# CIN tower: embedding features split into three bf16 parts, turned and replicated by bf16 matmuls, with the staging pipeline rearranged around a new PSUM stage

A Trainium2 kernel in raw Bass, reviewed for correctness before it was run.

## The reference

~~~python
import numpy as np
import jax
import jax.numpy as jnp
def _softmax(x, axis=-1):
    return jax.nn.softmax(x, axis=axis)
def _gelu(x):
    return jax.nn.gelu(x, approximate=True)
def _silu(x):
    return jax.nn.silu(x)
def _sigmoid(x):
    return jax.nn.sigmoid(x)
def _layernorm(x, axis=-1, eps=1e-05):
    m = jnp.mean(x, axis=axis, keepdims=True)
    v = jnp.var(x, axis=axis, keepdims=True)
    return (x - m) / jnp.sqrt(v + eps)
def _scatter_add(tgt, idx, src, axis=0):
    return tgt.at[idx].add(src)
def _segment_sum(src, seg, n):
    return jax.ops.segment_sum(src, seg, n)
kernel_name = 'mk_dlrm_tower_d1_rec_r8_c673d0'
def setup_inputs(seed: int=0):
    np.random.seed(seed)
    _w = jnp.asarray
    def _rec_inputs():
        import jax
        import jax.numpy as jnp
        _tk = jax.random.key(seed)
        dense_ctx = jax.random.normal(jax.random.fold_in(_tk, 190), (1024, 16), jnp.float32)
        ids = jnp.stack([jax.random.randint(jax.random.fold_in(_tk, 200 + f), (1024,), 0, v, jnp.int32) for f, v in enumerate([1250, 125000, 1000, 1000, 1250, 1000, 1250, 1000, 1250, 1250, 1250, 12500, 125000, 1250, 1250, 1000, 12500, 1250, 1250, 125000, 1000, 1250, 1000, 12500, 1000, 1000, 1250, 1250, 12500, 1000, 1000, 12500])], axis=1)
        tbl_0 = 0.05 * jax.random.normal(jax.random.fold_in(_tk, 500 + 0), (1250, 64), jnp.float32)
        tbl_1 = 0.05 * jax.random.normal(jax.random.fold_in(_tk, 500 + 1), (125000, 64), jnp.float32)
        tbl_2 = 0.05 * jax.random.normal(jax.random.fold_in(_tk, 500 + 2), (1000, 64), jnp.float32)
        tbl_3 = 0.05 * jax.random.normal(jax.random.fold_in(_tk, 500 + 3), (1000, 64), jnp.float32)
        tbl_4 = 0.05 * jax.random.normal(jax.random.fold_in(_tk, 500 + 4), (1250, 64), jnp.float32)
        tbl_5 = 0.05 * jax.random.normal(jax.random.fold_in(_tk, 500 + 5), (1000, 64), jnp.float32)
        tbl_6 = 0.05 * jax.random.normal(jax.random.fold_in(_tk, 500 + 6), (1250, 64), jnp.float32)
        tbl_7 = 0.05 * jax.random.normal(jax.random.fold_in(_tk, 500 + 7), (1000, 64), jnp.float32)
        tbl_8 = 0.05 * jax.random.normal(jax.random.fold_in(_tk, 500 + 8), (1250, 64), jnp.float32)
        tbl_9 = 0.05 * jax.random.normal(jax.random.fold_in(_tk, 500 + 9), (1250, 64), jnp.float32)
        tbl_10 = 0.05 * jax.random.normal(jax.random.fold_in(_tk, 500 + 10), (1250, 64), jnp.float32)
        tbl_11 = 0.05 * jax.random.normal(jax.random.fold_in(_tk, 500 + 11), (12500, 64), jnp.float32)
        tbl_12 = 0.05 * jax.random.normal(jax.random.fold_in(_tk, 500 + 12), (125000, 64), jnp.float32)
        tbl_13 = 0.05 * jax.random.normal(jax.random.fold_in(_tk, 500 + 13), (1250, 64), jnp.float32)
        tbl_14 = 0.05 * jax.random.normal(jax.random.fold_in(_tk, 500 + 14), (1250, 64), jnp.float32)
        tbl_15 = 0.05 * jax.random.normal(jax.random.fold_in(_tk, 500 + 15), (1000, 64), jnp.float32)
        tbl_16 = 0.05 * jax.random.normal(jax.random.fold_in(_tk, 500 + 16), (12500, 64), jnp.float32)
        tbl_17 = 0.05 * jax.random.normal(jax.random.fold_in(_tk, 500 + 17), (1250, 64), jnp.float32)
        tbl_18 = 0.05 * jax.random.normal(jax.random.fold_in(_tk, 500 + 18), (1250, 64), jnp.float32)
        tbl_19 = 0.05 * jax.random.normal(jax.random.fold_in(_tk, 500 + 19), (125000, 64), jnp.float32)
        tbl_20 = 0.05 * jax.random.normal(jax.random.fold_in(_tk, 500 + 20), (1000, 64), jnp.float32)
        tbl_21 = 0.05 * jax.random.normal(jax.random.fold_in(_tk, 500 + 21), (1250, 64), jnp.float32)
        tbl_22 = 0.05 * jax.random.normal(jax.random.fold_in(_tk, 500 + 22), (1000, 64), jnp.float32)
        tbl_23 = 0.05 * jax.random.normal(jax.random.fold_in(_tk, 500 + 23), (12500, 64), jnp.float32)
        tbl_24 = 0.05 * jax.random.normal(jax.random.fold_in(_tk, 500 + 24), (1000, 64), jnp.float32)
        tbl_25 = 0.05 * jax.random.normal(jax.random.fold_in(_tk, 500 + 25), (1000, 64), jnp.float32)
        tbl_26 = 0.05 * jax.random.normal(jax.random.fold_in(_tk, 500 + 26), (1250, 64), jnp.float32)
        tbl_27 = 0.05 * jax.random.normal(jax.random.fold_in(_tk, 500 + 27), (1250, 64), jnp.float32)
        tbl_28 = 0.05 * jax.random.normal(jax.random.fold_in(_tk, 500 + 28), (12500, 64), jnp.float32)
        tbl_29 = 0.05 * jax.random.normal(jax.random.fold_in(_tk, 500 + 29), (1000, 64), jnp.float32)
        tbl_30 = 0.05 * jax.random.normal(jax.random.fold_in(_tk, 500 + 30), (1000, 64), jnp.float32)
        tbl_31 = 0.05 * jax.random.normal(jax.random.fold_in(_tk, 500 + 31), (12500, 64), jnp.float32)
        _rk = jax.random.fold_in(_tk, 7)
        W_top1 = 0.0693375 * jax.random.normal(jax.random.fold_in(_tk, 801), (208, 512), jnp.float32)
        W_top2 = 0.0441942 * jax.random.normal(jax.random.fold_in(_tk, 802), (512, 256), jnp.float32)
        W_top3 = 0.0625 * jax.random.normal(jax.random.fold_in(_tk, 803), (256, 1), jnp.float32)
        b_top1 = jnp.zeros((512,), jnp.float32)
        b_top2 = jnp.zeros((256,), jnp.float32)
        return (dense_ctx, ids, tbl_0, tbl_1, tbl_2, tbl_3, tbl_4, tbl_5, tbl_6, tbl_7, tbl_8, tbl_9, tbl_10, tbl_11, tbl_12, tbl_13, tbl_14, tbl_15, tbl_16, tbl_17, tbl_18, tbl_19, tbl_20, tbl_21, tbl_22, tbl_23, tbl_24, tbl_25, tbl_26, tbl_27, tbl_28, tbl_29, tbl_30, tbl_31, W_top1, b_top1, W_top2, b_top2, W_top3)
    dense_ctx, ids, tbl_0, tbl_1, tbl_2, tbl_3, tbl_4, tbl_5, tbl_6, tbl_7, tbl_8, tbl_9, tbl_10, tbl_11, tbl_12, tbl_13, tbl_14, tbl_15, tbl_16, tbl_17, tbl_18, tbl_19, tbl_20, tbl_21, tbl_22, tbl_23, tbl_24, tbl_25, tbl_26, tbl_27, tbl_28, tbl_29, tbl_30, tbl_31, W_top1, b_top1, W_top2, b_top2, W_top3 = _rec_inputs()
    def _L0_rec_setup():
        import jax, jax.numpy as jnp
        import numpy as np
        B, F, D = (256, 32, 64)
        LAYER_SIZE = (128, 128)
        def _cin_layer(h, x0, W, b):
            bsz, H, d = h.shape
            M = x0.shape[1]
            z = jnp.einsum('bhd,bmd->bhmd', h, x0).reshape(bsz, H * M, d)
            out = jnp.einsum('bcd,oc->bod', z, W) + b[None, :, None]
            return jax.nn.relu(out)
        key = jax.random.key(seed)
        k1, k2, k3 = jax.random.split(key, 3)
        inputs = jax.random.normal(k1, (B, F, D), dtype=jnp.float32)
        W0 = jax.random.normal(k2, (LAYER_SIZE[0], F * F), dtype=jnp.float32) * 0.03
        b0 = jnp.zeros((LAYER_SIZE[0],), dtype=jnp.float32)
        W1 = jax.random.normal(k3, (LAYER_SIZE[1], LAYER_SIZE[0] // 2 * F), dtype=jnp.float32) * 0.03
        b1 = jnp.zeros((LAYER_SIZE[1],), dtype=jnp.float32)
        return {'inputs': inputs, 'W0': W0, 'b0': b0, 'W1': W1, 'b1': b1}
    _L0_rec_all = _L0_rec_setup()
    _L0_rec_in = {k: v for k, v in _L0_rec_all.items() if k in ('W0', 'b0', 'W1', 'b1')}
    del _L0_rec_all
    return {'dense_ctx': dense_ctx, 'ids': ids, 'tbl_0': tbl_0, 'tbl_1': tbl_1, 'tbl_2': tbl_2, 'tbl_3': tbl_3, 'tbl_4': tbl_4, 'tbl_5': tbl_5, 'tbl_6': tbl_6, 'tbl_7': tbl_7, 'tbl_8': tbl_8, 'tbl_9': tbl_9, 'tbl_10': tbl_10, 'tbl_11': tbl_11, 'tbl_12': tbl_12, 'tbl_13': tbl_13, 'tbl_14': tbl_14, 'tbl_15': tbl_15, 'tbl_16': tbl_16, 'tbl_17': tbl_17, 'tbl_18': tbl_18, 'tbl_19': tbl_19, 'tbl_20': tbl_20, 'tbl_21': tbl_21, 'tbl_22': tbl_22, 'tbl_23': tbl_23, 'tbl_24': tbl_24, 'tbl_25': tbl_25, 'tbl_26': tbl_26, 'tbl_27': tbl_27, 'tbl_28': tbl_28, 'tbl_29': tbl_29, 'tbl_30': tbl_30, 'tbl_31': tbl_31, 'W_top1': W_top1, 'b_top1': b_top1, 'W_top2': W_top2, 'b_top2': b_top2, 'W_top3': W_top3, 'L0_rec_W0': _L0_rec_in['W0'], 'L0_rec_b0': _L0_rec_in['b0'], 'L0_rec_W1': _L0_rec_in['W1'], 'L0_rec_b1': _L0_rec_in['b1']}
def reference(dense_ctx, ids, tbl_0, tbl_1, tbl_2, tbl_3, tbl_4, tbl_5, tbl_6, tbl_7, tbl_8, tbl_9, tbl_10, tbl_11, tbl_12, tbl_13, tbl_14, tbl_15, tbl_16, tbl_17, tbl_18, tbl_19, tbl_20, tbl_21, tbl_22, tbl_23, tbl_24, tbl_25, tbl_26, tbl_27, tbl_28, tbl_29, tbl_30, tbl_31, W_top1, b_top1, W_top2, b_top2, W_top3, L0_rec_W0, L0_rec_b0, L0_rec_W1, L0_rec_b1):
    import jax
    import jax.numpy as jnp
    def _L0_rec_ref(inputs, W0, b0, W1, b1):
        import jax, jax.numpy as jnp
        import numpy as np
        B, F, D = (256, 32, 64)
        LAYER_SIZE = (128, 128)
        def _cin_layer(h, x0, W, b):
            bsz, H, d = h.shape
            M = x0.shape[1]
            z = jnp.einsum('bhd,bmd->bhmd', h, x0).reshape(bsz, H * M, d)
            out = jnp.einsum('bcd,oc->bod', z, W) + b[None, :, None]
            return jax.nn.relu(out)
        out0 = _cin_layer(inputs, inputs, W0, b0)
        half = LAYER_SIZE[0] // 2
        next_hidden = out0[:, :half, :]
        direct0 = out0[:, half:, :]
        direct1 = _cin_layer(next_hidden, inputs, W1, b1)
        result = jnp.concatenate([direct0, direct1], axis=1)
        return jnp.sum(result, axis=-1)
    e = jnp.stack([tbl_0[ids[:, 0]], tbl_1[ids[:, 1]], tbl_2[ids[:, 2]], tbl_3[ids[:, 3]], tbl_4[ids[:, 4]], tbl_5[ids[:, 5]], tbl_6[ids[:, 6]], tbl_7[ids[:, 7]], tbl_8[ids[:, 8]], tbl_9[ids[:, 9]], tbl_10[ids[:, 10]], tbl_11[ids[:, 11]], tbl_12[ids[:, 12]], tbl_13[ids[:, 13]], tbl_14[ids[:, 14]], tbl_15[ids[:, 15]], tbl_16[ids[:, 16]], tbl_17[ids[:, 17]], tbl_18[ids[:, 18]], tbl_19[ids[:, 19]], tbl_20[ids[:, 20]], tbl_21[ids[:, 21]], tbl_22[ids[:, 22]], tbl_23[ids[:, 23]], tbl_24[ids[:, 24]], tbl_25[ids[:, 25]], tbl_26[ids[:, 26]], tbl_27[ids[:, 27]], tbl_28[ids[:, 28]], tbl_29[ids[:, 29]], tbl_30[ids[:, 30]], tbl_31[ids[:, 31]]], axis=1)
    z = _L0_rec_ref(e, L0_rec_W0, L0_rec_b0, L0_rec_W1, L0_rec_b1)
    z = z.reshape(z.shape[0], -1)
    h = jnp.concatenate([z, dense_ctx], axis=1)
    h = jnp.maximum(h @ W_top1 + b_top1, 0.0)
    h = jnp.maximum(h @ W_top2 + b_top2, 0.0)
    y = h @ W_top3
    return y
_drawn_inputs = setup_inputs
def setup_inputs(seed=0):
    import zlib
    import numpy as np
    out = dict(_drawn_inputs(seed))
    spreads = {'b_top1': (0.0, 2.0),
     'b_top2': (0.0, 2.0),
     'L0_rec_b0': (0.0, 0.1),
     'L0_rec_b1': (0.0, 0.584)}
    factors = {'tbl_0': 8.0,
     'tbl_1': 8.0,
     'tbl_2': 8.0,
     'tbl_3': 8.0,
     'tbl_4': 8.0,
     'tbl_5': 8.0,
     'tbl_6': 8.0,
     'tbl_7': 8.0,
     'tbl_8': 8.0,
     'tbl_9': 8.0,
     'tbl_10': 8.0,
     'tbl_11': 8.0,
     'tbl_12': 8.0,
     'tbl_13': 8.0,
     'tbl_14': 8.0,
     'tbl_15': 8.0,
     'tbl_16': 8.0,
     'tbl_17': 8.0,
     'tbl_18': 8.0,
     'tbl_19': 8.0,
     'tbl_20': 8.0,
     'tbl_21': 8.0,
     'tbl_22': 8.0,
     'tbl_23': 8.0,
     'tbl_24': 8.0,
     'tbl_25': 8.0,
     'tbl_26': 8.0,
     'tbl_27': 8.0,
     'tbl_28': 8.0,
     'tbl_29': 8.0,
     'tbl_30': 8.0,
     'tbl_31': 8.0,
     'L0_rec_W0': 8.0,
     'L0_rec_W1': 7.734,
     'dense_ctx': 8.0}
    for name, (base, spread) in spreads.items():
        noise = np.random.default_rng([zlib.crc32(name.encode()), seed]).standard_normal(out[name].shape)
        drawn = base * np.exp(spread * noise) if base else spread * noise
        out[name] = jnp.asarray(drawn.astype(out[name].dtype))
    for name, factor in factors.items():
        out[name] = (out[name] * factor).astype(out[name].dtype)
    return out
~~~

## The kernel before

This version passed the check below.

~~~python
import numpy as np
import concourse.bass as bass
import concourse.mybir as mybir
from contextlib import ExitStack
def cin_tower_program(nc, ids, ident, w0_fwd, w0_rev, w1, b0, b1, dense, wt1a, wt1b, bt1, wt2, bt2,
                      wt3, tables, y):
    fp32 = mybir.dt.float32
    ALU = mybir.AluOpType
    ACT = mybir.ActivationFunctionType
    AX = mybir.AxisListType
    P = 128
    Q = 32
    F = len(tables)
    D = tables[0].shape[1]
    B = y.shape[0]
    G = B // P
    ND = 4
    N = ND * P
    BPG = D // ND
    T = G * BPG
    NR = F // 4
    RT = NR + 1
    CHUNKS = [(0, 2), (2, 4), (4, 6), (6, 8), (8, 9)]
    NC = len(CHUNKS)
    Z0 = NR // 2 + 1
    Z1 = 2 * NR
    ZH = Z1 // 2
    ZT = Z0 + Z1
    NZ = 7
    SL = 8 * F
    ES = F + 24
    HID = 64
    J1 = wt1a.shape[1] // P
    J2 = wt2.shape[2] // P
    GATHERED = 16 * F
    with ExitStack() as ctx:
        def sb(name, shape, dt=fp32):
            return ctx.enter_context(nc.sbuf_tensor(name, shape, dt))
        def sem(name):
            return ctx.enter_context(nc.semaphore(name))
        ids_sb = sb("ids_sb", [P, G * F], mybir.dt.int32)
        ident_sb = sb("ident_sb", [P, P])
        w0_sb = sb("w0_sb", [P, Z0, P])
        w0r_sb = sb("w0r_sb", [P, Z0 - 2, P])
        w1_sb = sb("w1_sb", [P, Z1, P])
        b0_sb = sb("b0_sb", [P, 1])
        b1_sb = sb("b1_sb", [P, 1])
        wt1a_sb = sb("wt1a_sb", [P, J1 * P])
        wt1b_sb = sb("wt1b_sb", [P, J1 * P])
        bt1_sb = sb("bt1_sb", [P, J1])
        wt2_sb = sb("wt2_sb", [P, J1, J2 * P])
        bt2_sb = sb("bt2_sb", [P, J2])
        wt3_sb = sb("wt3_sb", [P, J2])
        emb = sb("emb", [P, ES, 2, D])
        stage = sb("stage", [P, 2, ND, SL])
        feat = sb("feat", [P, 2, RT, N])
        prod = sb("prod", [P, NZ, N])
        hid = sb("hid", [P, 2, 2, N])
        rel0 = sb("rel0", [P, 2, N])
        rel1 = sb("rel1", [P, 2, N])
        acc0 = sb("acc0", [P, G * N])
        acc1 = sb("acc1", [P, G * N])
        top_a = sb("top_a", [P, B])
        top_b = sb("top_b", [P, B])
        h1 = sb("h1", [P, J1, B])
        h2 = sb("h2", [P, J2, B])
        y_sb = sb("y_sb", [1, B])
        turn = [ctx.enter_context(nc.psum_tensor(f"turn{i}", [P, 2 * N], fp32)) for i in range(2)]
        out0 = [ctx.enter_context(nc.psum_tensor(f"out0_{i}", [P, N], fp32)) for i in range(2)]
        out1 = [ctx.enter_context(nc.psum_tensor(f"out1_{i}", [P, N], fp32)) for i in range(2)]
        banks = [turn[0][:, 0:N], turn[0][:, N:2 * N], turn[1][:, 0:N], turn[1][:, N:2 * N],
                 out0[0][:, :], out0[1][:, :], out1[0][:, :], out1[1][:, :]]
        ids_loaded = sem("ids_loaded")
        gathered = sem("gathered")
        doubled = sem("doubled")
        ident_loaded = sem("ident_loaded")
        w0_loaded = sem("w0_loaded")
        w0_summed = sem("w0_summed")
        w1_loaded = sem("w1_loaded")
        bias_loaded = sem("bias_loaded")
        top_loaded = sem("top_loaded")
        acc_cleared = sem("acc_cleared")
        staged = sem("staged")
        turned = sem("turned")
        feat_ready = sem("feat_ready")
        prod_ready = sem("prod_ready")
        prod_used = sem("prod_used")
        hid_ready = sem("hid_ready")
        rel0_ready = sem("rel0_ready")
        rel1_ready = sem("rel1_ready")
        pooled0 = sem("pooled0")
        pooled1 = sem("pooled1")
        folded = sem("folded")
        top_sum = sem("top_sum")
        top_act = sem("top_act")
        stored = sem("stored")
        def wait(eng, semaphore, value):
            if not isinstance(value, int) or value > 0:
                eng.wait_ge(semaphore, value)
        def products_before(t):
            return Z0 + ZT * t
        def layer0_done(t):
            return products_before(t) - ZH if not (isinstance(t, int) and t == 0) else Z0
        def layer1_done(t):
            return products_before(t + 1) - (Z0 if is_last(t) else 0)
        def steps(eng, step):
            step(0, 0)
            step(1, 1)
            with eng.Fori(1, T // 2 - 1) as pair:
                step(pair * 2, 0)
                step(pair * 2 + 1, 1)
            step(T - 2, 0)
            step(T - 1, 1)
        def is_last(t):
            return isinstance(t, int) and t == T - 1
        block = ctx.enter_context(nc.Block())
        @block.sync
        def _(sp):
            sp.dma_start(ids_sb[:, :], ids).then_inc(ids_loaded, 16)
            sp.dma_start(ident_sb[:, :], ident).then_inc(ident_loaded, 16)
            sp.dma_start(w0_sb[:, :, :], w0_fwd).then_inc(w0_loaded, 16)
            sp.dma_start(w0r_sb[:, :, :], w0_rev).then_inc(w0_loaded, 16)
            sp.dma_start(b0_sb[:, :], b0).then_inc(bias_loaded, 16)
            sp.dma_start(b1_sb[:, :], b1).then_inc(bias_loaded, 16)
            sp.dma_start(w1_sb[:, :, :], w1).then_inc(w1_loaded, 16)
            sp.dma_start(top_a[0:HID, :], dense).then_inc(top_loaded, 16)
            sp.dma_start(wt1a_sb[:, :], wt1a).then_inc(top_loaded, 16)
            sp.dma_start(wt1b_sb[:, :], wt1b).then_inc(top_loaded, 16)
            sp.dma_start(bt1_sb[:, :], bt1).then_inc(top_loaded, 16)
            sp.dma_start(wt2_sb[:, :, :], wt2).then_inc(top_loaded, 16)
            sp.dma_start(bt2_sb[:, :], bt2).then_inc(top_loaded, 16)
            sp.dma_start(wt3_sb[:, :], wt3).then_inc(top_loaded, 16)
            sp.wait_ge(top_act, 2 * J1 + 2 * J2 + 2)
            sp.dma_start(y.rearrange("b a -> a b"), y_sb[:, :]).then_inc(stored, 16)
            sp.wait_ge(stored, 16)
        @block.gpsimd
        def _(pool):
            def gather(g, par):
                for f in range(F):
                    nc.gpsimd.indirect_dma_start(
                        emb[:, f, par, :], None, tables[f],
                        bass.IndirectOffsetOnAxis(ap=ids_sb[:, g * F + f:g * F + f + 1], axis=0)).then_inc(gathered, 16)
                pool.wait_ge(gathered, GATHERED * (g + 1))
                nc.gpsimd.tensor_copy(emb[:, F:ES, par, :], emb[:, 0:ES - F, par, :]).then_inc(doubled, 1)
            pool.wait_ge(ids_loaded, 16)
            gather(0, 0)
            nc.gpsimd.memset(acc0[:, :], 0.0).then_inc(acc_cleared, 1)
            nc.gpsimd.memset(acc1[:, :], 0.0).then_inc(acc_cleared, 1)
            gather(1, 1)
            for g in range(2, G):
                pool.wait_ge(staged, BPG * (g - 1))
                gather(g, g % 2)
        @block.scalar
        def _(act):
            def stage_block(t, par):
                wait(act, doubled, t // BPG + 1)
                wait(act, turned, NC * (t - 1))
                for turn8, lo in ((8, 0), (0, SL // 2)):
                    src = bass.AP(emb, (t & (2 * BPG - 1)) * ND,
                                  [[ES * 2 * D, P], [1, ND], [turn8 * 2 * D, 4], [2 * D, F]])
                    dst = stage[:, par, :, lo:lo + SL // 2].rearrange("p d (c f) -> p d c f", f=F)
                    last = nc.scalar.activation(dst, src, ACT.Copy)
                last.then_inc(staged, 1)
            def copy_chunk(t, par, c):
                lo, hi = CHUNKS[c]
                n = (NC * par + c) % 2
                wait(act, turned, NC * t + c + 1)
                nc.scalar.activation(feat[:, par, lo:hi, :],
                                     turn[n][:, 0:(hi - lo) * N].rearrange("p (r n) -> p r n", n=N),
                                     ACT.Copy).then_inc(feat_ready, 1)
            def relu0(t, par):
                wait(act, prod_used, layer0_done(t))
                for q in (0, 2):
                    last = nc.scalar.activation(hid[Q * q:Q * q + HID, par, 0, :], out0[par][0:HID, :],
                                                ACT.Relu, bias=b0_sb[0:HID, :])
                last.then_inc(hid_ready, 1)
                for q in range(4):
                    h = (q + 1) % 2
                    last = nc.scalar.activation(hid[Q * q:Q * q + Q, par, 1, :], out0[par][Q * h:Q * h + Q, :],
                                                ACT.Relu, bias=b0_sb[Q * h:Q * h + Q, :])
                last.then_inc(hid_ready, 1)
                wait(act, pooled0, t - 1)
                nc.scalar.activation(rel0[HID:P, par, :], out0[par][HID:P, :], ACT.Relu,
                                     bias=b0_sb[HID:P, :]).then_inc(rel0_ready, 1)
            def relu1(t, par):
                wait(act, prod_used, layer1_done(t))
                wait(act, pooled1, t - 1)
                nc.scalar.activation(rel1[:, par, :], out1[par][:, :], ACT.Relu,
                                     bias=b1_sb[:, :]).then_inc(rel1_ready, 1)
            stage_block(0, 0)
            stage_block(1, 1)
            for c in range(NC):
                copy_chunk(0, 0, c)
            act.wait_ge(bias_loaded, 32)
            relu0(0, 0)
            def step(t, par):
                if not is_last(t):
                    wait(act, prod_ready, products_before(t))
                    copy_chunk(t + 1, 1 - par, 0)
                    copy_chunk(t + 1, 1 - par, 1)
                if not (isinstance(t, int) and t == 0):
                    relu1(t - 1, 1 - par)
                if not is_last(t):
                    for c in range(2, NC):
                        copy_chunk(t + 1, 1 - par, c)
                    relu0(t + 1, 1 - par)
                if not (isinstance(t, int) and t >= T - 2):
                    stage_block(t + 2, par)
            steps(act, step)
            relu1(T - 1, 1)
            act.wait_ge(top_loaded, 16 * 7)
            for half in range(2):
                for j in range(J1):
                    act.wait_ge(top_sum, half * J1 + j + 1)
                    nc.scalar.activation(h1[:, j, half * N:half * N + N], banks[half * J1 + j], ACT.Relu,
                                         bias=bt1_sb[:, j:j + 1]).then_inc(top_act, 1)
            for half in range(2):
                for j in range(J2):
                    act.wait_ge(top_sum, 2 * J1 + half * J2 + j + 1)
                    nc.scalar.activation(h2[:, j, half * N:half * N + N], banks[half * J2 + j], ACT.Relu,
                                         bias=bt2_sb[:, j:j + 1]).then_inc(top_act, 1)
            for half in range(2):
                act.wait_ge(top_sum, 2 * J1 + 2 * J2 + half + 1)
                nc.scalar.activation(y_sb[:, half * N:half * N + N], banks[4 + half][0:1, :], ACT.Copy)\
                    .then_inc(top_act, 1)
        @block.vector
        def _(dve):
            def next_slot(n, slot):
                wait(dve, prod_used, n - NZ + 1)
                return prod[:, slot, :]
            def products0(t, par, n, slot):
                for k in range(Z0):
                    wait(dve, feat_ready, NC * t + (k + 1) // 2 + 1)
                    z = next_slot(n + k, (slot + k) % NZ)
                    nc.vector.tensor_tensor(z, feat[:, par, 0, :], feat[:, par, 1 + k, :],
                                            op=ALU.mult).then_inc(prod_ready, 1)
            def products1(t, par, way, n, slot):
                wait(dve, hid_ready, 2 * t + way + 1)
                if way == 0:
                    wait(dve, feat_ready, NC * (t + 1))
                for k in range(NR):
                    z = next_slot(n + k, (slot + k) % NZ)
                    nc.vector.tensor_tensor(z, hid[:, par, way, :], feat[:, par, 1 + k, :],
                                            op=ALU.mult).then_inc(prod_ready, 1)
            def pool0(t, par):
                wait(dve, rel0_ready, t + 1)
                wait(dve, pooled0, t)
                a = acc0[HID:P, bass.ds((t // BPG) * N, N)]
                nc.vector.tensor_tensor(a, a, rel0[HID:P, par, :], op=ALU.add).then_inc(pooled0, 1)
            def pool1(t, par):
                wait(dve, rel1_ready, t + 1)
                wait(dve, pooled1, t)
                a = acc1[:, bass.ds((t // BPG) * N, N)]
                nc.vector.tensor_tensor(a, a, rel1[:, par, :], op=ALU.add).then_inc(pooled1, 1)
            dve.wait_ge(w0_loaded, 32)
            nc.vector.tensor_tensor(w0_sb[:, 1:Z0 - 1, :], w0_sb[:, 1:Z0 - 1, :], w0r_sb[:, :, :], op=ALU.add)\
                .then_inc(w0_summed, 1)
            products0(0, 0, 0, 0)
            dve.wait_ge(acc_cleared, 2)
            def step(t, par):
                n = products_before(t)
                slot = (Z0 + ZT * par) % NZ
                products1(t, par, 0, n, slot)
                pool0(t, par)
                if not is_last(t):
                    products0(t + 1, 1 - par, n + ZH, (slot + ZH) % NZ)
                    n, slot = n + Z0, slot + Z0
                if not (isinstance(t, int) and t == 0):
                    pool1(t - 1, 1 - par)
                products1(t, par, 1, n + ZH, (slot + ZH) % NZ)
            steps(dve, step)
            pool1(T - 1, 1)
            dve.wait_ge(top_loaded, 16 * 7)
            dve.wait_ge(pooled0, T)
            dve.wait_ge(pooled1, T)
            HG = G // 2
            for half in range(2):
                cols = slice(half * HG * N, (half + 1) * HG * N)
                for acc, top, lo in ((acc0, top_a, HID), (acc1, top_b, 0)):
                    nc.vector.tensor_reduce(
                        top[lo:P, half * N:half * N + N].rearrange("p (g b) -> p g b", b=P),
                        acc[lo:P, cols].rearrange("p (g d b) -> p g b d", d=ND, b=P),
                        axis=AX.X, op=ALU.add).then_inc(folded, 1)
        @block.tensor
        def _(pe):
            def turn_chunk(t, par, c):
                lo, hi = CHUNKS[c]
                n = (NC * par + c) % 2
                if c == 0:
                    wait(pe, staged, t + 1)
                wait(pe, feat_ready, NC * t + c - 1)
                for r in range(lo, hi):
                    for d in range(ND):
                        slot = r - 1 if r else SL // 2
                        features = stage[:, par, d, slot:slot + P]
                        at = (r - lo) * N + d * P
                        last = nc.tensor.matmul(turn[n][:, at:at + P], features, ident_sb[:, :],
                                                start=True, stop=True, is_transpose=True)
                last.then_inc(turned, 1)
            def layer0(t, par, n, slot):
                wait(pe, rel0_ready, t - 1)
                for k in range(Z0):
                    wait(pe, prod_ready, n + k + 1)
                    last = nc.tensor.matmul(out0[par][:, :], w0_sb[:, k, :],
                                            prod[:, (slot + k) % NZ, :],
                                            start=(k == 0), stop=(k == Z0 - 1))
                    last.then_inc(prod_used, 1)
            def layer1(t, par, k, n, slot):
                if k == 0:
                    wait(pe, rel1_ready, t - 1)
                wait(pe, prod_ready, n + 1)
                nc.tensor.matmul(out1[par][:, :], w1_sb[:, k, :], prod[:, slot % NZ, :],
                                 start=(k == 0), stop=(k == Z1 - 1)).then_inc(prod_used, 1)
            pe.wait_ge(ident_loaded, 16)
            for c in range(NC):
                turn_chunk(0, 0, c)
            pe.wait_ge(w0_summed, 1)
            layer0(0, 0, 0, 0)
            pe.wait_ge(w1_loaded, 16)
            def step(t, par):
                n = products_before(t)
                slot = (Z0 + ZT * par) % NZ
                for k in range(ZH):
                    if k < NC and not is_last(t):
                        turn_chunk(t + 1, 1 - par, k)
                    layer1(t, par, k, n + k, slot + k)
                if not is_last(t):
                    layer0(t + 1, 1 - par, n + ZH, (slot + ZH) % NZ)
                    n, slot = n + Z0, slot + Z0
                for k in range(ZH, Z1):
                    layer1(t, par, k, n + k, slot + k)
            steps(pe, step)
            pe.wait_ge(top_loaded, 16 * 7)
            pe.wait_ge(rel1_ready, T)
            for half in range(2):
                cols = slice(half * N, half * N + N)
                pe.wait_ge(folded, 2 * half + 2)
                for j in range(J1):
                    bank = banks[half * J1 + j]
                    nc.tensor.matmul(bank, wt1a_sb[:, j * P:j * P + P], top_a[:, cols], start=True, stop=False)
                    nc.tensor.matmul(bank, wt1b_sb[:, j * P:j * P + P], top_b[:, cols], start=False, stop=True)\
                        .then_inc(top_sum, 1)
            for half in range(2):
                cols = slice(half * N, half * N + N)
                pe.wait_ge(top_act, (half + 1) * J1)
                for j in range(J2):
                    for i in range(J1):
                        last = nc.tensor.matmul(banks[half * J2 + j], wt2_sb[:, i, j * P:j * P + P], h1[:, i, cols],
                                                start=(i == 0), stop=(i == J1 - 1))
                    last.then_inc(top_sum, 1)
            for half in range(2):
                cols = slice(half * N, half * N + N)
                pe.wait_ge(top_act, 2 * J1 + (half + 1) * J2)
                for i in range(J2):
                    last = nc.tensor.matmul(banks[4 + half][0:1, :], wt3_sb[:, i:i + 1], h2[:, i, cols],
                                            start=(i == 0), stop=(i == J2 - 1))
                last.then_inc(top_sum, 1)
def kernel(**inputs):
    import concourse.bacc as _bacc
    from concourse.bass_utils import run_bass_kernel_spmd as _run
    P, F = 128, 32
    x = {k: np.asarray(v) for k, v in inputs.items()}
    B = x["ids"].shape[0]
    G = B // P
    f = np.arange(F)
    def partner(k, q):
        return (f + k + 8 * q + 8 * (f + k >= F)) % F
    w0 = x["L0_rec_W0"].reshape(P, F, F)
    fwd = np.zeros((P, 5, P), np.float32)
    rev = np.zeros((P, 3, P), np.float32)
    w1s = x["L0_rec_W1"].reshape(P, 2, F, F)
    w1 = np.zeros((P, 16, P), np.float32)
    for q in range(4):
        rows = slice(F * q, F * q + F)
        for k in range(8):
            if k < 5:
                fwd[rows, k, :] = w0[:, f, partner(k, q)].T
            if 0 < k < 4:
                rev[rows, k - 1, :] = w0[:, partner(k, q), f].T
            for way in range(2):
                w1[rows, way * 8 + k, :] = w1s[:, (q + way) % 2, f, partner(k, q)].T
    wt1 = x["W_top1"]
    nd = x["dense_ctx"].shape[1]
    wt1a = np.zeros((P, wt1.shape[1]), np.float32)
    wt1a[0:nd] = wt1[192:192 + nd]
    wt1a[64:128] = wt1[0:64]
    dense = np.zeros((64, B), np.float32)
    dense[0:nd] = x["dense_ctx"].T
    arrays = {
        "ids": x["ids"].reshape(G, P, F).transpose(1, 0, 2).reshape(P, G * F),
        "ident": np.eye(P, dtype=np.float32),
        "w0_fwd": fwd, "w0_rev": rev, "w1": w1,
        "b0": x["L0_rec_b0"].reshape(P, 1), "b1": x["L0_rec_b1"].reshape(P, 1),
        "dense": dense, "wt1a": wt1a, "wt1b": wt1[64:192],
        "bt1": x["b_top1"].reshape(4, P).T,
        "wt2": x["W_top2"].reshape(4, P, 256).transpose(1, 0, 2),
        "bt2": x["b_top2"].reshape(2, P).T,
        "wt3": x["W_top3"].reshape(2, P).T,
    }
    names = list(arrays)
    for i in range(F):
        arrays[f"tbl_{i}"] = x[f"tbl_{i}"]
    nc = _bacc.Bacc("TRN2", target_bir_lowering=False, num_devices=1)
    aps, feed = {}, {}
    for name, a in arrays.items():
        a = np.ascontiguousarray(a)
        feed[f"in_{name}_dram"] = a
        aps[name] = nc.dram_tensor(f"in_{name}_dram", a.shape, mybir.dt.from_np(a.dtype), kind="ExternalInput").ap()
    y = nc.dram_tensor("out_0_dram", (B, 1), mybir.dt.float32, kind="ExternalOutput").ap()
    cin_tower_program(nc, *[aps[n] for n in names], [aps[f"tbl_{i}"] for i in range(F)], y)
    r = _run(nc, [feed], core_ids=[0])
    return r.results[0]["out_0_dram"]
~~~

## The change

The change replaces 36 fp32 transposes per block with four bf16 matmuls against the identity and nine bf16 matmuls against a 0/1 selection matrix. GpSimd splits each gathered embedding into three bf16 parts whose sum restores the fp32 value, so the selection matmul rebuilds full-precision features in PSUM while it copies them to the four partition quadrants. A new bank `turn_x` and buffer `turned_x` hold the turned parts. To make room, `out0` becomes a single bank, and staging runs one block further ahead so that PE finds its input ready.

~~~diff
--- before.py
+++ after.py
@@ -1,11 +1,12 @@
 import numpy as np
 import concourse.bass as bass
 import concourse.mybir as mybir
 from contextlib import ExitStack
-def cin_tower_program(nc, ids, ident, w0_fwd, w0_rev, w1, b0, b1, dense, wt1a, wt1b, bt1, wt2, bt2,
+def cin_tower_program(nc, ids, ident, select, w0_fwd, w0_rev, w1, b0, b1, dense, wt1a, wt1b, bt1, wt2, bt2,
                       wt3, tables, y):
     fp32 = mybir.dt.float32
+    bf16 = mybir.dt.bfloat16
     ALU = mybir.AluOpType
     ACT = mybir.ActivationFunctionType
     AX = mybir.AxisListType
     P = 128
@@ -26,10 +27,13 @@
     Z1 = 2 * NR
     ZH = Z1 // 2
     ZT = Z0 + Z1
     NZ = 7
-    SL = 8 * F
-    ES = F + 24
+    PARTS = 3
+    PF = PARTS * F
+    SPLITS = 4
+    DS = D // SPLITS
+    BPS = DS // ND
     HID = 64
     J1 = wt1a.shape[1] // P
     J2 = wt2.shape[2] // P
     GATHERED = 16 * F
@@ -38,9 +42,10 @@
             return ctx.enter_context(nc.sbuf_tensor(name, shape, dt))
         def sem(name):
             return ctx.enter_context(nc.semaphore(name))
         ids_sb = sb("ids_sb", [P, G * F], mybir.dt.int32)
-        ident_sb = sb("ident_sb", [P, P])
+        ident_sb = sb("ident_sb", [P, P], bf16)
+        select_sb = sb("select_sb", [PF, RT, P], bf16)
         w0_sb = sb("w0_sb", [P, Z0, P])
         w0r_sb = sb("w0r_sb", [P, Z0 - 2, P])
         w1_sb = sb("w1_sb", [P, Z1, P])
         b0_sb = sb("b0_sb", [P, 1])
@@ -50,10 +55,13 @@
         bt1_sb = sb("bt1_sb", [P, J1])
         wt2_sb = sb("wt2_sb", [P, J1, J2 * P])
         bt2_sb = sb("bt2_sb", [P, J2])
         wt3_sb = sb("wt3_sb", [P, J2])
-        emb = sb("emb", [P, ES, 2, D])
-        stage = sb("stage", [P, 2, ND, SL])
+        emb = sb("emb", [P, F, D])
+        rest = sb("rest", [P, DS, F])
+        parts = sb("parts", [P, 2, D, PF], bf16)
+        stage = sb("stage", [P, 2, ND, PF], bf16)
+        turned_x = sb("turned_x", [PF, 2, N], bf16)
         feat = sb("feat", [P, 2, RT, N])
         prod = sb("prod", [P, NZ, N])
         hid = sb("hid", [P, 2, 2, N])
         rel0 = sb("rel0", [P, 2, N])
@@ -65,24 +73,28 @@
         h1 = sb("h1", [P, J1, B])
         h2 = sb("h2", [P, J2, B])
         y_sb = sb("y_sb", [1, B])
         turn = [ctx.enter_context(nc.psum_tensor(f"turn{i}", [P, 2 * N], fp32)) for i in range(2)]
-        out0 = [ctx.enter_context(nc.psum_tensor(f"out0_{i}", [P, N], fp32)) for i in range(2)]
+        turn_x = ctx.enter_context(nc.psum_tensor("turn_x", [P, N], fp32))
+        out0 = ctx.enter_context(nc.psum_tensor("out0", [P, N], fp32))
         out1 = [ctx.enter_context(nc.psum_tensor(f"out1_{i}", [P, N], fp32)) for i in range(2)]
         banks = [turn[0][:, 0:N], turn[0][:, N:2 * N], turn[1][:, 0:N], turn[1][:, N:2 * N],
-                 out0[0][:, :], out0[1][:, :], out1[0][:, :], out1[1][:, :]]
+                 turn_x[:, :], out0[:, :], out1[0][:, :], out1[1][:, :]]
         ids_loaded = sem("ids_loaded")
         gathered = sem("gathered")
-        doubled = sem("doubled")
+        split_step = sem("split_step")
+        split = sem("split")
         ident_loaded = sem("ident_loaded")
         w0_loaded = sem("w0_loaded")
         w0_summed = sem("w0_summed")
         w1_loaded = sem("w1_loaded")
         bias_loaded = sem("bias_loaded")
         top_loaded = sem("top_loaded")
         acc_cleared = sem("acc_cleared")
         staged = sem("staged")
-        turned = sem("turned")
+        x_turned = sem("x_turned")
+        x_copied = sem("x_copied")
+        selected = sem("selected")
         feat_ready = sem("feat_ready")
         prod_ready = sem("prod_ready")
         prod_used = sem("prod_used")
         hid_ready = sem("hid_ready")
@@ -117,8 +129,9 @@
         @block.sync
         def _(sp):
             sp.dma_start(ids_sb[:, :], ids).then_inc(ids_loaded, 16)
             sp.dma_start(ident_sb[:, :], ident).then_inc(ident_loaded, 16)
+            sp.dma_start(select_sb[:, :, :], select).then_inc(ident_loaded, 16)
             sp.dma_start(w0_sb[:, :, :], w0_fwd).then_inc(w0_loaded, 16)
             sp.dma_start(w0r_sb[:, :, :], w0_rev).then_inc(w0_loaded, 16)
             sp.dma_start(b0_sb[:, :], b0).then_inc(bias_loaded, 16)
             sp.dma_start(b1_sb[:, :], b1).then_inc(bias_loaded, 16)
@@ -134,64 +147,85 @@
             sp.dma_start(y.rearrange("b a -> a b"), y_sb[:, :]).then_inc(stored, 16)
             sp.wait_ge(stored, 16)
         @block.gpsimd
         def _(pool):
-            def gather(g, par):
+            def gather(g):
                 for f in range(F):
                     nc.gpsimd.indirect_dma_start(
-                        emb[:, f, par, :], None, tables[f],
-                        bass.IndirectOffsetOnAxis(ap=ids_sb[:, g * F + f:g * F + f + 1], axis=0)).then_inc(gathered, 16)
+                        emb[:, f, :], None, tables[f],
+                        bass.IndirectOffsetOnAxis(ap=ids_sb[:, g * F + f:g * F + f + 1], axis=0))\
+                        .then_inc(gathered, 16)
+            def split_rows(g):
                 pool.wait_ge(gathered, GATHERED * (g + 1))
-                nc.gpsimd.tensor_copy(emb[:, F:ES, par, :], emb[:, 0:ES - F, par, :]).then_inc(doubled, 1)
+                if g >= 2:
+                    pool.wait_ge(staged, BPG * (g - 1))
+                for h in range(SPLITS):
+                    n = 3 * (g * SPLITS + h)
+                    x = emb[:, :, h * DS:(h + 1) * DS].rearrange("p f d -> p d f")
+                    p0, p1, p2 = (parts[:, g % 2, h * DS:(h + 1) * DS, F * i:F * i + F] for i in range(PARTS))
+                    nc.gpsimd.tensor_copy(p0, x).then_inc(split_step, 1)
+                    pool.wait_ge(split_step, n + 1)
+                    if g + h > 0:
+                        pool.wait_ge(split, g * SPLITS + h)
+                    nc.gpsimd.tensor_tensor(rest[:, :, :], x, p0, op=ALU.subtract).then_inc(split_step, 1)
+                    pool.wait_ge(split_step, n + 2)
+                    nc.gpsimd.tensor_copy(p1, rest[:, :, :]).then_inc(split_step, 1)
+                    pool.wait_ge(split_step, n + 3)
+                    nc.gpsimd.tensor_tensor(p2, rest[:, :, :], p1, op=ALU.subtract).then_inc(split, 1)
             pool.wait_ge(ids_loaded, 16)
-            gather(0, 0)
-            nc.gpsimd.memset(acc0[:, :], 0.0).then_inc(acc_cleared, 1)
-            nc.gpsimd.memset(acc1[:, :], 0.0).then_inc(acc_cleared, 1)
-            gather(1, 1)
-            for g in range(2, G):
-                pool.wait_ge(staged, BPG * (g - 1))
-                gather(g, g % 2)
+            for g in range(G):
+                if g >= 1:
+                    pool.wait_ge(split, SPLITS * g)
+                gather(g)
+                if g == 0:
+                    nc.gpsimd.memset(acc0[:, :], 0.0).then_inc(acc_cleared, 1)
+                    nc.gpsimd.memset(acc1[:, :], 0.0).then_inc(acc_cleared, 1)
+                split_rows(g)
         @block.scalar
         def _(act):
             def stage_block(t, par):
-                wait(act, doubled, t // BPG + 1)
-                wait(act, turned, NC * (t - 1))
-                for turn8, lo in ((8, 0), (0, SL // 2)):
-                    src = bass.AP(emb, (t & (2 * BPG - 1)) * ND,
-                                  [[ES * 2 * D, P], [1, ND], [turn8 * 2 * D, 4], [2 * D, F]])
-                    dst = stage[:, par, :, lo:lo + SL // 2].rearrange("p d (c f) -> p d c f", f=F)
-                    last = nc.scalar.activation(dst, src, ACT.Copy)
-                last.then_inc(staged, 1)
+                wait(act, split, t // BPS + 1)
+                wait(act, x_turned, t - 1)
+                src = bass.AP(parts, (t & (2 * BPG - 1)) * (ND * PF), [[2 * D * PF, P], [1, ND * PF]])
+                nc.scalar.activation(stage[:, par, :, :].rearrange("p d s -> p (d s)"), src, ACT.Copy)\
+                    .then_inc(staged, 1)
+            def copy_x(t, par):
+                wait(act, x_turned, t + 1)
+                wait(act, selected, NC * (t - 1))
+                nc.scalar.activation(turned_x[:, par, :], turn_x[0:PF, :], ACT.Copy).then_inc(x_copied, 1)
             def copy_chunk(t, par, c):
                 lo, hi = CHUNKS[c]
                 n = (NC * par + c) % 2
-                wait(act, turned, NC * t + c + 1)
+                wait(act, selected, NC * t + c + 1)
                 nc.scalar.activation(feat[:, par, lo:hi, :],
                                      turn[n][:, 0:(hi - lo) * N].rearrange("p (r n) -> p r n", n=N),
                                      ACT.Copy).then_inc(feat_ready, 1)
             def relu0(t, par):
                 wait(act, prod_used, layer0_done(t))
                 for q in (0, 2):
-                    last = nc.scalar.activation(hid[Q * q:Q * q + HID, par, 0, :], out0[par][0:HID, :],
+                    last = nc.scalar.activation(hid[Q * q:Q * q + HID, par, 0, :], out0[0:HID, :],
                                                 ACT.Relu, bias=b0_sb[0:HID, :])
                 last.then_inc(hid_ready, 1)
                 for q in range(4):
                     h = (q + 1) % 2
-                    last = nc.scalar.activation(hid[Q * q:Q * q + Q, par, 1, :], out0[par][Q * h:Q * h + Q, :],
+                    last = nc.scalar.activation(hid[Q * q:Q * q + Q, par, 1, :], out0[Q * h:Q * h + Q, :],
                                                 ACT.Relu, bias=b0_sb[Q * h:Q * h + Q, :])
                 last.then_inc(hid_ready, 1)
                 wait(act, pooled0, t - 1)
-                nc.scalar.activation(rel0[HID:P, par, :], out0[par][HID:P, :], ACT.Relu,
+                nc.scalar.activation(rel0[HID:P, par, :], out0[HID:P, :], ACT.Relu,
                                      bias=b0_sb[HID:P, :]).then_inc(rel0_ready, 1)
             def relu1(t, par):
                 wait(act, prod_used, layer1_done(t))
                 wait(act, pooled1, t - 1)
                 nc.scalar.activation(rel1[:, par, :], out1[par][:, :], ACT.Relu,
                                      bias=b1_sb[:, :]).then_inc(rel1_ready, 1)
             stage_block(0, 0)
             stage_block(1, 1)
+            copy_x(0, 0)
+            copy_x(1, 1)
             for c in range(NC):
                 copy_chunk(0, 0, c)
+            stage_block(2, 0)
             act.wait_ge(bias_loaded, 32)
             relu0(0, 0)
             def step(t, par):
                 if not is_last(t):
@@ -204,9 +238,11 @@
                     for c in range(2, NC):
                         copy_chunk(t + 1, 1 - par, c)
                     relu0(t + 1, 1 - par)
                 if not (isinstance(t, int) and t >= T - 2):
-                    stage_block(t + 2, par)
+                    copy_x(t + 2, par)
+                if not (isinstance(t, int) and t >= T - 3):
+                    stage_block(t + 3, 1 - par)
             steps(act, step)
             relu1(T - 1, 1)
             act.wait_ge(top_loaded, 16 * 7)
             for half in range(2):
@@ -282,27 +318,30 @@
                         acc[lo:P, cols].rearrange("p (g d b) -> p g b d", d=ND, b=P),
                         axis=AX.X, op=ALU.add).then_inc(folded, 1)
         @block.tensor
         def _(pe):
-            def turn_chunk(t, par, c):
+            def turn_parts(t, par):
+                wait(pe, staged, t + 1)
+                wait(pe, x_copied, t)
+                for d in range(ND):
+                    last = nc.tensor.matmul(turn_x[0:PF, d * P:d * P + P], stage[:, par, d, :], ident_sb[:, :],
+                                            start=True, stop=True)
+                last.then_inc(x_turned, 1)
+            def select_chunk(t, par, c):
                 lo, hi = CHUNKS[c]
                 n = (NC * par + c) % 2
                 if c == 0:
-                    wait(pe, staged, t + 1)
+                    wait(pe, x_copied, t + 1)
                 wait(pe, feat_ready, NC * t + c - 1)
                 for r in range(lo, hi):
-                    for d in range(ND):
-                        slot = r - 1 if r else SL // 2
-                        features = stage[:, par, d, slot:slot + P]
-                        at = (r - lo) * N + d * P
-                        last = nc.tensor.matmul(turn[n][:, at:at + P], features, ident_sb[:, :],
-                                                start=True, stop=True, is_transpose=True)
-                last.then_inc(turned, 1)
+                    last = nc.tensor.matmul(turn[n][:, (r - lo) * N:(r - lo) * N + N], select_sb[:, r, :],
+                                            turned_x[:, par, :], start=True, stop=True)
+                last.then_inc(selected, 1)
             def layer0(t, par, n, slot):
-                wait(pe, rel0_ready, t - 1)
+                wait(pe, rel0_ready, t)
                 for k in range(Z0):
                     wait(pe, prod_ready, n + k + 1)
-                    last = nc.tensor.matmul(out0[par][:, :], w0_sb[:, k, :],
+                    last = nc.tensor.matmul(out0[:, :], w0_sb[:, k, :],
                                             prod[:, (slot + k) % NZ, :],
                                             start=(k == 0), stop=(k == Z0 - 1))
                     last.then_inc(prod_used, 1)
             def layer1(t, par, k, n, slot):
@@ -310,24 +349,28 @@
                     wait(pe, rel1_ready, t - 1)
                 wait(pe, prod_ready, n + 1)
                 nc.tensor.matmul(out1[par][:, :], w1_sb[:, k, :], prod[:, slot % NZ, :],
                                  start=(k == 0), stop=(k == Z1 - 1)).then_inc(prod_used, 1)
-            pe.wait_ge(ident_loaded, 16)
+            pe.wait_ge(ident_loaded, 32)
+            turn_parts(0, 0)
+            turn_parts(1, 1)
             for c in range(NC):
-                turn_chunk(0, 0, c)
+                select_chunk(0, 0, c)
             pe.wait_ge(w0_summed, 1)
             layer0(0, 0, 0, 0)
             pe.wait_ge(w1_loaded, 16)
             def step(t, par):
                 n = products_before(t)
                 slot = (Z0 + ZT * par) % NZ
                 for k in range(ZH):
                     if k < NC and not is_last(t):
-                        turn_chunk(t + 1, 1 - par, k)
+                        select_chunk(t + 1, 1 - par, k)
                     layer1(t, par, k, n + k, slot + k)
                 if not is_last(t):
                     layer0(t + 1, 1 - par, n + ZH, (slot + ZH) % NZ)
                     n, slot = n + Z0, slot + Z0
+                if not (isinstance(t, int) and t >= T - 2):
+                    turn_parts(t + 2, par)
                 for k in range(ZH, Z1):
                     layer1(t, par, k, n + k, slot + k)
             steps(pe, step)
             pe.wait_ge(top_loaded, 16 * 7)
@@ -356,16 +399,23 @@
                                             start=(i == 0), stop=(i == J2 - 1))
                 last.then_inc(top_sum, 1)
 def kernel(**inputs):
     import concourse.bacc as _bacc
+    from ml_dtypes import bfloat16 as bf16
     from concourse.bass_utils import run_bass_kernel_spmd as _run
     P, F = 128, 32
     x = {k: np.asarray(v) for k, v in inputs.items()}
     B = x["ids"].shape[0]
     G = B // P
     f = np.arange(F)
     def partner(k, q):
-        return (f + k + 8 * q + 8 * (f + k >= F)) % F
+        return (f + k + 8 * q) % F
+    select = np.zeros((3, F, 9, P), bf16)
+    for q in range(4):
+        select[:, f, 0, F * q + f] = 1
+        for k in range(8):
+            select[:, partner(k, q), 1 + k, F * q + f] = 1
+    select = select.reshape(3 * F, 9, P)
     w0 = x["L0_rec_W0"].reshape(P, F, F)
     fwd = np.zeros((P, 5, P), np.float32)
     rev = np.zeros((P, 3, P), np.float32)
     w1s = x["L0_rec_W1"].reshape(P, 2, F, F)
@@ -387,9 +437,9 @@
     dense = np.zeros((64, B), np.float32)
     dense[0:nd] = x["dense_ctx"].T
     arrays = {
         "ids": x["ids"].reshape(G, P, F).transpose(1, 0, 2).reshape(P, G * F),
-        "ident": np.eye(P, dtype=np.float32),
+        "ident": np.eye(P, dtype=bf16), "select": select,
         "w0_fwd": fwd, "w0_rev": rev, "w1": w1,
         "b0": x["L0_rec_b0"].reshape(P, 1), "b1": x["L0_rec_b1"].reshape(P, 1),
         "dense": dense, "wt1a": wt1a, "wt1b": wt1[64:192],
         "bt1": x["b_top1"].reshape(4, P).T,
~~~

## The check

The check is the build for the chip, then a run in the instruction-level simulator with its race detector on. The run must end, and the outputs must be finite and agree with the reference within bounds. The ways it can end:

A. it passes
B. a data race: two accesses to the same memory (SBUF, PSUM or DRAM) that nothing orders, a PSUM bank conflict among them
C. a semaphore race: a wait that different increments can meet, or an increment or clear that is not ordered with a wait and can change what the wait sees
D. deadlock or hang: instructions wait on each other for ever, whether the build finds the cycle, the simulator stops, or the run times out
E. NaN or inf turns up in an output or on the way
F. wrong values: finite, but they differ from the reference by more than the check allows
G. a read of memory that was never written or still holds another tile's data, or an access out of bounds
H. the build refuses the kernel: no space, an operand or instruction that the hardware rules do not allow, or a check of the builder such as low-precision accumulation
I. the chip stops the program with an error

## The review, before the run

Constants: G=8, BPG=16, T=128, NC=5, Z0=5, ZT=21, SPLITS=4, BPS=4, PF=96.

**Space.** SBUF comes to about 199,720 bytes per partition. The Trainium skill's SBUF page gives about 208 KiB usable (212,992), so it fits. PSUM is 4 + 1 + 1 + 2 = 8 banks, exactly full.

**GpSimd split.**
- Each (g, h) makes three `split_step` increments and one `split` increment. The waits n+1, n+2, n+3 order p0, `rest`, p1 and p2.
- `rest` is rewritten only after `pool.wait_ge(split, g * SPLITS + h)`.
- `emb` is gathered again only after `split >= SPLITS * g`.
- `parts[g % 2]` is rewritten only after `staged >= BPG * (g - 1)`, when group g-2 is fully staged.
- Total `split` increments over the kernel: 8 × 4 = 32.

**stage, turn_x, turned_x.**
- `stage_block(t)` waits `x_turned >= t-1`, so turn t-2 has read the slot.
- `turn_parts(t)` waits `x_copied >= t`, so `turn_x` has been drained.
- `copy_x(t)` waits `selected >= NC*(t-1)`, so the selects of block t-2 are done.
- `select_chunk` waits `x_copied >= t+1`, and `feat_ready >= NC*t+c-1` for its `turn` bank.
- All of these are safe.

**Single out0.** `wait(pe, rel0_ready, t)` puts layer0(t) after the last ACT read of block t-1. The earlier hid reads precede it in ACT order, which the `last.then_inc` pattern already relied on. It closes no cycle, since relu0(t) runs in ACT step t-1.

**Layout and numerics.**
- The select row is 32·i + f, matching `F * i`.
- Offsets k + 8q cover 0..31 once in layer 1. In layer 0, fwd (k=0..4) and rev (k=1..3) also cover each offset once.
- Three bf16 parts carry the fp32 significand, and the intermediate bf16 copies are exact.
- The four `start=True` matmuls in one `turn_x` bank clear bits, not data (the Trainium skill's PSUM page), and none of the four accumulates.
- The `parts` offset `(t & 31) * 384` matches a row of 12,288 elements.

**Loop ends: the place to trust least.**
- `steps` peels t=0, 1, 126 and 127. `Fori(1, T // 2 - 1)` runs pair = 1..62, so t = 2..125 is symbolic.
- A guard of the form `isinstance(t, int) and ...` can only skip work in the peeled trips.
- The old `stage_block(t + 2, par)` reached block 127 at t=125, so two peeled trips at the end were enough.
- The new code reads `if not (isinstance(t, int) and t >= T - 3): stage_block(t + 3, 1 - par)`. T-3 is 125, which is the second half of the loop's last trip, where t is no int. The guard does not fire and `stage_block(128, 0)` is issued.
- Its first line, `wait(act, split, t // BPS + 1)`, asks for 128 // 4 + 1 = 33. GpSimd makes only 32 increments, and nothing else touches `split`. ACT never passes this wait.

**What stops then.**
- ACT has done `copy_x(127)` but never enters step 126, so `feat_ready` stays at 5 × 127 = 635.
- PE in step 126 issues chunks 0 and 1 of block 127 (waits 634 and 635). It blocks at chunk 2, which needs 636.
- DVE finishes `products1(126, way 0)` and `pool0(126)`, then `products0(127)` waits for `feat_ready` 636.
- SP waits on `top_act` for ever, and the output is never stored.
- The address mask `& 31` hides the overrun from any bounds check, so the wait is where it shows.
- A fourth peeled trip at the end, or a stage distance of two with the staging call moved ahead of `copy_x`, would remove it.

No earlier race turned up. Mixed fp32/bf16 operands on GpSimd leave a small chance of a build refusal.

A 2%, B 2%, C 1%, D 90%, E 0.5%, F 1%, G 0.5%, H 2.5%, I 0.5%.

Forecast: D.

## The result

The version deadlocked.

~~~text
DeadlockException: Deadlock detected!
simulate(): machine quiescent with 39 timeline(s) still parked — deadlock:
  core 0 I-1333: parked on SemWait { wait: SyncWait { sync_type: semaphore, id: 103, ant_name: Some("split"), wait_mode: sem_ge_reg, wait_value: None, wait_reg: Some("Activation_tmp_1330") }, receive_overhead_ns: 4 }
  core 0 I-1816: parked on SemWait { wait: SyncWait { sync_type: semaphore, id: 115, ant_name: Some("feat_ready"), wait_mode: sem_ge_imm, wait_value: Some(636), wait_reg: None }, receive_overhead_ns: 11 }
  core 0 I-2338: parked on DeviceAcquire { device: Engine { engine: PE, component: WAIT_STAGE }, role: OTHER, parts: DeviceParts { mask: 65535, mode: 0 } }
  core 0 I-2338: parked on SemWait { wait: SyncWait { sync_type: semaphore, id: 115, ant_name: Some("feat_ready"), wait_mode: sem_ge_imm, wait_value: Some(636), wait_reg: None }, receive_overhead_ns: 29 }
  core 0 I-2339: parked on DeviceAcquire { device: Engine { engine: PE, component: WAIT_STAGE }, role: OTHER, parts: DeviceParts { mask: 65535, mode: 0 } }
  core 0 I-2341: parked on DeviceAcquire { device: Engine { engine: PE, component: WAIT_STAGE }, role: OTHER, parts: DeviceParts { mask: 65535, mode: 0 } }
  core 0 I-2343: parked on DeviceAcquire { device: Engine { engine: PE, component: WAIT_STAGE }, role: OTHER, parts: DeviceParts { mask: 65535, mode: 0 } }
  core 0 I-2344: parked on DeviceAcquire { device: Engine { engine: PE, component: WAIT_STAGE }, role: OTHER, parts: DeviceParts { mask: 65535, mode: 0 } }
  core 0 I-2346: parked on DeviceAcquire { device: Engine { engine: PE, component: WAIT_STAGE }, role: OTHER, parts: DeviceParts { mask: 65535, mode: 0 } }
  core 0 I-2348: parked on DeviceAcquire { device: Engine { engine: PE, component: WAIT_STAGE }, role: OTHER, parts: DeviceParts { mask: 65535, mode: 0 } }
  core 0 I-2350: parked on DeviceAcquire { device: Engine { engine: PE, component: WAIT_STAGE }, role: OTHER, parts: DeviceParts { mask: 65535, mode: 0 } }
  core 0 I-2475: parked on SemWait { wait: SyncWait { sync_type: semaphore, id: 96, ant_name: Some("barrier_Pool_Activation_PE_DVE_SP_gather"), wait_mode: sem_ge_imm, wait_value: Some(4), wait_reg: None }, receive_overhead_ns: 8 }
  core 0 I-68: parked on SemWait { wait: SyncWait { sync_type: semaphore, id: 125, ant_name: Some("top_act"), wait_mode: sem_ge_imm, wait_value: Some(14), wa
~~~

## The repair

A later version passed the same check. Against the failing version:

~~~diff
--- before.py
+++ after.py
@@ -118,11 +118,11 @@
         def steps(eng, step):
             step(0, 0)
             step(1, 1)
-            with eng.Fori(1, T // 2 - 1) as pair:
+            with eng.Fori(1, T // 2 - 2) as pair:
                 step(pair * 2, 0)
                 step(pair * 2 + 1, 1)
-            step(T - 2, 0)
-            step(T - 1, 1)
+            for t in range(T - 4, T):
+                step(t, t % 2)
         def is_last(t):
             return isinstance(t, int) and t == T - 1
         block = ctx.enter_context(nc.Block())
~~~

## Why

**The fault.** The change moves staging to three blocks ahead and guards it with `if not (isinstance(t, int) and t >= T - 3):` before `stage_block(t + 3, 1 - par)`. `steps` was left as it was. It peels t = 0, 1, T - 2 and T - 1, and runs the rest under `with eng.Fori(1, T // 2 - 1) as pair:`.

With T = 128, the loop covers pair = 1..62, so t = 2..125. In those trips t is no Python int, so an `isinstance(t, int)` guard can never skip anything. The first trip that must skip is T - 3 = 125, the second half of the last loop trip. `stage_block(128, 0)` is therefore issued for a block that does not exist; the last real one is 127.

**The arithmetic.** `stage_block` opens with `wait(act, split, t // BPS + 1)`. Here BPS = DS // ND = 16 // 4 = 4, so block 128 asks for 128 // 4 + 1 = 33. Only `split_rows` increments `split`, once per (g, h): 8 × 4 = 32. No line after the last of these can raise it further, so this is a wait without a supplier, not a cycle.

**How the rest stops.**
- In ACT's order, `stage_block(128, 0)` ends step 125. Step 126, which after a wait on `prod_ready` would issue `copy_chunk(127, 1, 0)`, comes after it.
- Blocks 0..126 are copied, so `feat_ready` stays at 127 × 5 = 635.
- On PE in step 126, `select_chunk(127, 1, c)` waits for 635 + c - 1. Chunks 0 and 1 pass; chunk 2 needs 636.
- On DVE in step 126, `products0(127, ...)` at k = 0 waits for 635 + 0 + 1 = 636.
- SP waits for `top_act` at 2·4 + 2·2 + 2 = 14.

**The message agrees,** as far as it is printed (13 of its 39 entries). One instruction is parked on `split` with `sem_ge_reg` and `Activation_tmp_1330`, a register wait on the Activation engine, as a symbolic t would give. Two are parked on `feat_ready` with the immediate 636, as the peeled trip t = 126 would give. The remaining PE entries shown are parked on that engine's `WAIT_STAGE`. The end barrier waits for a count of 4; GpSimd is the only engine with no unmet kernel wait, so it is presumably the one standing there, all its splits done.

**The repair.** `with eng.Fori(1, T // 2 - 2) as pair:` ends the loop at pair = 61, t = 123. `for t in range(T - 4, T):` with `step(t, t % 2)` unrolls t = 124..127 as ints. Step 124 stages block 127, and at t = 125 the guard fires. ACT then stages blocks 0..127, 128 in all, and the largest `split` wait is 127 // 4 + 1 = 32, which GpSimd supplies.

Both lines are needed: the shorter loop alone would drop trips 124 and 125. Three int trips at the end would satisfy the guard, but the loop takes trips in pairs, so four are peeled. `t % 2` gives the same parity as before.

This is a cure. The surplus stage is no longer issued, and the wait itself is unchanged. `steps` also serves DVE and PE, whose own guards test T - 2 or `is_last` and did not need the change. No other line was touched, and the repaired version passed. The split, the selection matmuls and the single `out0` therefore had no part in the failure.

**Not settled.** The message does not print the register's value or the semaphore's count; 33 and 32 come from the code. Lowering the `split` wait alone was not run.

## On a chip

It would hang on a chip as well: the wait for 33 is an ordinary semaphore wait on ACT and the program contains only 32 increments of `split`. This rests on the code and on the Trainium skill's page on debugging hangs, which names unsatisfiable semaphore waits as a cause; no chip run is shown.

## The review in hindsight

The review was right in both letter and cause. The deciding step was to write out which values of t are Python ints: "t = 2..125 is symbolic", set against "T-3 is 125, which is the second half of the loop's last trip". It then compared the wait of 33 with the 32 increments.

It also carried the stall on to the other engines. It put `feat_ready` at 635, with PE's chunk 2 and DVE's `products0(127)` both needing 636, and SP on `top_act`; the tool printed those waits.

The remedy is worded tersely: "A fourth peeled trip at the end". Two trips were peeled there. A third is the least the guard needs, and the paired loop makes it four, so two trips had to be added; read as four peeled trips, the remedy is the repair. The alternative it names, "a stage distance of two", was not run.

## What to carry to other kernels

When a loop has peeled ends and guards of the form `isinstance(t, int) and ...`, list the first value of t at which each guard must fire and check that it lies in the peeled part. Lengthening a prefetch distance moves that value earlier, so the number of peeled trips may have to grow with it, here rounded up to the loop's unroll of two. For each wait in the last symbolic trip, put its largest value beside the total of increments in the whole program. An address wrapped by a mask will not show the overrun; the semaphore count may, as it did here.
